# A change to a kernel

A Trainium2 kernel in raw Bass. Each change is traced through the code before it is run; then its result is given, and at the end why.

## The inputs

The reference program's inputs, by name, type and shape:

~~~text
L0_attn_x: float32 [32, 256, 128]
L0_attn_Wq: float32 [128, 128]
L0_attn_bq: float32 [128]
L0_attn_Wk: float32 [128, 128]
L0_attn_bk: float32 [128]
L0_attn_Wv: float32 [128, 128]
L0_attn_bv: float32 [128]
L0_attn_Wo: float32 [128, 128]
L0_attn_bo: float32 [128]
L0_attn_g: float32 [16]
L0_attn_Wg1: float32 [64, 128]
L0_attn_bg1: float32 [64]
L0_attn_Wg2: float32 [16, 64]
L0_attn_bg2: float32 [16]
L0_ffn_gate_w: float32 [128, 4]
L0_ffn_gate_b: float32 [4]
L0_ffn_dp_w1: float32 [128, 64]
L0_ffn_dp_b1: float32 [64]
L0_ffn_dp_w2: float32 [64, 1]
L0_ffn_dp_b2: float32 [1]
L0_ffn_ew1: float32 [4, 128, 256]
L0_ffn_eb1: float32 [4, 256]
L0_ffn_ew2: float32 [4, 256, 128]
L0_ffn_eb2: float32 [4, 128]
L0_c: float32 [32, 128]
L0_wmod: float32 [128, 768]
L1_attn_Wq: float32 [128, 128]
L1_attn_Wkv: float32 [128, 256]
L1_attn_Wo: float32 [128, 128]
L1_ffn_Wg: float32 [128, 8]
L1_ffn_bg: float32 [8]
L1_ffn_W1: float32 [8, 128, 512]
L1_ffn_b1: float32 [8, 512]
L1_ffn_W2: float32 [8, 512, 128]
L1_ffn_b2: float32 [8, 128]
L1_c: float32 [32, 128]
L1_wmod: float32 [128, 768]
~~~

## The kernel

This version passes the check below. Parts that the changes do not touch are left out, as marked.

~~~python
from contextlib import ExitStack
import concourse.bass as bass
from concourse import mybir
F32 = mybir.dt.float32
F16 = mybir.dt.float16
BF16 = mybir.dt.bfloat16
I32 = mybir.dt.int32
ALU = mybir.AluOpType
ACT = mybir.ActivationFunctionType
AX = mybir.AxisListType
B, T, D = 32, 256, 128
P = 128
TT = T // P
NT = B * TT
H, DH = 16, 8
HG = 4
NJ = H // HG
HID = 64
# ... lines 19 to 27 left out
CH = 8
# ... lines 29 to 32 left out
NX = [HID, E0 + HID, 0, E1]
NMOD = [(0, SA, CA), (0, SB, CB), (1, SA, CA), (1, SB, CB)]
def program(nc, a, out):
    ctx = ExitStack()
    with ctx:
        def sb(name, shape, dt=F32):
            return ctx.enter_context(nc.sbuf_tensor(name, shape, dt))
# ... lines 40 to 44 left out
        hT = sb("hT", [P, NT * P])
        rows = sb("rows", [P, B, D])
        modT = [sb(f"modT{l}", [P, 6, B]) for l in range(2)]
        wqkv = [sb(f"wqkv{l}", [P, 3 * D]) for l in range(2)]
        wo = [sb(f"wo{l}", [P, D]) for l in range(2)]
        bqkv = sb("bqkv", [P, 3 * D])
# ... lines 51 to 55 left out
        wg2 = sb("wg2", [HID, H])
        bg2 = sb("bg2", [B, H])
        gst = sb("gst", [B, H])
# ... lines 59 to 61 left out
        w2 = [sb("w2_0", [P, E0 * F0, D]), shared[:, half:2 * half].rearrange("p (e d) -> p e d", d=D)]
        b1 = [sb("b1_0", [P, E0 * F0]), sb("b1_1", [P, E1 * F1])]
        b2 = [sb("b2_0", [E0, D]), sb("b2_1", [E1, D])]
        logit = [sb("logit0", [P, NT, E0]), sb("logit1", [P, NT, E1])]
        comb = [sb("comb0", [P, NT, E0]), sb("comb1", [P, NT, E1])]
        zdp = sb("zdp", [P, NT, 1])
        gsum = sb("gsum", [HID, B])
        gateB = sb("gateB", [P, B, H])
        ident = sb("ident", [P, P])
# ... lines 71 to 76 stand in the diff
        ce = [sb(f"ce{l}", [P, B]) for l in range(2)]
        pt = sb("pt", [P, 4, 2, 512])
        free = pt[:].rearrange("p a b c -> p (a b c)")
        wmod = [free[:, l * 6 * D:(l + 1) * 6 * D] for l in range(2)]
        graw, gsign, gmag = [free[0:B, 12 * D + n * 4 * D:12 * D + (n + 1) * 4 * D].rearrange(
            "p (n d) -> p n d", n=4) for n in range(3)]
        gl = sb("gl", [B, H])
        gs = sb("gs", [B, H])
# ... lines 85 to 89 left out
        z = sb("z", [P, 2, TT, D])
        hcur = sb("hcur", [P, 2, T])
        xt = sb("xt", [P, 2, TT, HID + E0])
        rt = sb("rt", [P, NT, E1])
        rank = sb("rank", [P, NT, E1])
# ... lines 95 to 101 stand in the diff
        nt = sb("nt", [P, 2 * TT * H, 1])
        st = sb("st", [P, 2, TT * H, 4, DH], F16)
        qsT = sb("qsT", [P, NJ, T], F16)
        qz = shared[:, 0:HG * NJ * T].bitcast(F16).rearrange("p (b g j t) -> p b g j t", b=2, g=HG, j=NJ)
        ksT = sb("ksT", [P, 2, NJ, T], F16)
        vs = sb("vs", [P, 2, TT, H, 32])
        oT = sb("oT", [P, NJ, T])
        rs = sb("rs", [P, TT * H, 1])
        an = sb("an", [P, TT * H, DH])
        aT = sb("aT", [P, T])
        ao = sb("ao", [P, TT, D])
        mx = sb("mx", [P, TT, NJ, HG])
# ... lines 114 to 117 left out
        SP = [pb("SP0", [P, 2, 512]), pb("SP1", [P, 2, 512])]
        OP = pb("OP", [P, 2, 512])
        M = pb("M", [P, 2, 512])
        bank = [SP[0][:, 0, :], SP[0][:, 1, :], SP[1][:, 0, :], SP[1][:, 1, :],
                OP[:, 0, :], OP[:, 1, :], M[:, 0, :], M[:, 1, :]]
        g_dram = [nc.dram_tensor(f"g_dram{n}", (B, D), F32, kind="Internal").ap() for n in range(4)]
        gate_dram = nc.dram_tensor("gate_dram", (B, H), F32, kind="Internal").ap()
        phase_end = sem("phase_end")
# ... lines 126 to 130 left out
        idents = sem("idents")
        silu_e, silu_r = sem("silu_e"), sem("silu_r")
        mod_mm, mod_cp, g_mm, g_fin = sem("mod_mm"), sem("mod_cp"), sem("g_mm"), sem("g_fin")
        gl_mm, gl_in, gl_exp, gl_fin = sem("gl_mm"), sem("gl_in"), sem("gl_exp"), sem("gl_fin")
# ... lines 135 to 141 stand in the diff
        ENGINES = 5
        def phase(eng, n):
            eng.drain().then_inc(phase_end, 1)
            eng.wait_ge(phase_end, ENGINES * n)
        LOADS = [(wqkv[0], "wqkv0"), (wqkv[1], "wqkv1"), (wo[0], "wo0"), (wo[1], "wo1"),
                 (bqkv, "bqkv0"), (bo, "bo0"), (wx[0], "wx0"), (wx[1], "wx1"), (wx[3], "wx3"),
# ... lines 148 to 154 left out
        def _(sp):
# ... lines 156 to 186 left out
            with sp.Fori(0, NG) as g:
                sp.wait_ge(exp_s[1]["done"], g + 1)
                sp.dma_start(od[:, bass.ts(g, GT), :], x_sb[:, bass.ts(g, GT), :]).then_inc(y_out, 16)
            sp.wait_ge(y_out, 16 * NG)
# ... lines 191 to 196 stand in the diff
            pool.memset(ones[:], 1.0)
            pool.drain()
            pool.affine_select(out=ident[:], in_=ident[:], compare_op=ALU.not_equal, fill=1.0,
                               base=0, pattern=[[-1, P]], channel_multiplier=1)
# ... lines 201 to 205 left out
            pool.tensor_copy(ident16[:], ident[:])
            pool.tensor_copy(identb[:], ident[:])
            pool.memset(vs[:], 0.0)
            pool.memset(shared[:, 0:HG * NJ * T], 0.0)
            pool.drain()
            pool.memset(vs[:, :, :, :, DH:DH + 1], 1.0)
            pool.drain().then_inc(idents, 1)
            def keep(n):
# ... lines 214 to 230 stand in the diff
                        pool.tensor_tensor(nt[:], rn[:], rn[:], ALU.mult)
                        pool.drain()
                        pool.tensor_tensor(nt[:], nt[:], n2[:], ALU.mult)
                        pool.drain()
                        pool.tensor_scalar(nt[:], nt[:], -0.5, 1.5, ALU.mult, ALU.add)
                        pool.drain()
                        last = pool.tensor_tensor(rn[:], rn[:], nt[:], ALU.mult)
# ... lines 238 to 267 stand in the diff
                    if not first:
                        pool.wait_ge(s["done"], g - 1)
                        pool.wait_ge(s["cT"], g - 1)
                    pool.tensor_copy(ccur[l][:, par], comb[l][:, bass.ts(g, GT), :]).then_inc(s["c"], 1)
                one(0, 0, True)
                one(1, 1, True)
                with pool.Fori(1, NG // 2) as i:
# ... lines 275 to 296 left out
        def _(act):
# ... lines 298 to 302 left out
            def norm(n):
                s, (l, sh, sc) = norm_s[n], NMOD[n]
                def mod(b, par, first=False):
                    act.wait_ge(s["zT"], b + 1)
                    if not first:
                        act.wait_ge(s["hT"], b - 1)
                        if NX[n]:
                            act.wait_ge(s["x"], b - 1)
                    act.activation(hcur[:, par, :], bank[par][:, 0:T], ACT.Identity,
                                   bias=modT[l][:, sh, bass.ds(b, 1)],
                                   scale=modT[l][:, sc, bass.ds(b, 1)]).then_inc(s["h"], 1)
# ... lines 314 to 316 left out
                def one(b, par, first=False, lag=True):
                    mod(b, par, first)
                    if n == 0 and lag:
                        gelu(b - 1, 1 - par)
# ... lines 321 to 334 left out
            def attention(l):
                s = att_s[l]
                W = 512 if l == 0 else 384
                def prep(b, par, first=False):
                    n = 3 if l else 2
                    if not first:
                        act.wait_ge(s["qz"], b)
                    for i, dst in enumerate([qsT[:], ksT[:, par]]):
                        act.wait_ge(s["sT"], n * b + i + 1)
                        act.activation(dst.rearrange("p j t -> p (j t)"),
                                       M[:, i, :].bitcast(F16), ACT.Copy).then_inc(s["sE"], 1)
                def prep_again(b, par):
                    if l:
                        act.wait_ge(s["sT"], 3 * b + 3)
                        act.activation(qsT[:].rearrange("p j t -> p (j t)"),
                                       M[:, 0, :].bitcast(F16), ACT.Copy).then_inc(s["sE"], 1)
                def tail_o(b, first=False):
                    for i in range(2):
                        act.wait_ge(s["pv"], CH * b + 4 * i + 4)
                        act.activation(oT[:].rearrange("p j t -> p (j t)")[:, i * 512:i * 512 + 512],
# ... lines 355 to 361 stand in the diff
                        act.wait_ge(s["pv"], CH * b + u - 3)
                    act.activation(pt[:, u % 4, :, 0:W], SP[u % 2][:, :, 0:W], ACT.Exp,
                                   scale=SCALE).then_inc(s["exp"], 1)
                def one(b, par, first=False, tail=True, nxt=True):
                    if tail:
# ... lines 367 to 375 stand in the diff
                prep(0, 0, True)
                prep_again(0, 0)
                one(0, 0, True, tail=False)
                one(1, 1)
                with act.Fori(1, B // 2 - 1) as i:
# ... lines 381 to 383 left out
                one(B - 1, 1, nxt=False)
# ... lines 385 to 390 left out
                def one(g, par, first=False):
                    for e in range(E):
                        for f in range(F):
                            k = e * F + f
                            act.wait_ge(s["hid"], E * F * g + k + 1)
                            if f == 0 and not (first and par == 0 and e < 2):
                                act.wait_ge(s["y"], E * g + e - 1)
                            act.activation(hid[:, e % 2, f, :], bank[k % 4], ACT.Relu,
                                           bias=b1[l][:, k:k + 1]).then_inc(s["relu"], 1)
# ... lines 400 to 423 left out
        def _(dve):
# ... lines 425 to 431 left out
            for l in range(2):
                dve.tensor_tensor(ce[l][:], ce[l][:], cT[l][:], ALU.mult).then_inc(silu_r, 1)
# ... lines 434 to 437 left out
            for l in range(2):
                dve.tensor_scalar(modT[l][:, CA, :], modT[l][:, CA, :], 1.0, None, ALU.add)
                dve.tensor_scalar(modT[l][:, CB, :], modT[l][:, CB, :], 1.0, None, ALU.add).then_inc(mod_cp, 1)
# ... lines 441 to 443 left out
            flat = [v.rearrange("p n d -> p (n d)") for v in (graw, gsign, gmag)]
# ... lines 445 to 449 left out
            dve.scalar_tensor_tensor(flat[0], flat[1], -1.0, flat[2], ALU.add, ALU.mult).then_inc(g_fin, 1)
            def guess(y, x):
# ... lines 452 to 465 left out
            def norm(n):
# ... lines 467 to 488 left out
                def ln(b, par, first=False):
                    if not first:
                        dve.wait_ge(s["zT"], b - 1)
                    for t in range(TT):
                        k = bass.ds(2 * b + t, 1)
                        dve.tensor_scalar(z[:, par, t, :], x_sb[:, 2 * b + t, :], mean[:, k],
                                          rstd[:, k], ALU.subtract, ALU.mult).then_inc(s["z"], 1)
                def extra(b, par):
# ... lines 497 to 500 left out
                    src = bank[2 + par][:, 0:TT * nx].rearrange("p (t x) -> p t x", t=TT)
                    bias = bx[n][:].unsqueeze(1).to_broadcast([P, TT, nx])
                    if n == 3:
                        dve.tensor_tensor(logit[1][:, bass.ts(b, TT), :], src, bias, ALU.add).then_inc(s["xin"], 1)
                        return
                    dve.tensor_tensor(xt[:, par, :, 0:nx], src, bias, ALU.add).then_inc(s["xin"], 1)
# ... lines 507 to 514 left out
                def sums(b, par):
                    if n == 0:
                        dve.wait_ge(s["gmm"], b + 1)
                        dve.tensor_copy(gsum[:, bass.ds(b, 1)], bank[4 + par][0:HID, 0:1]).then_inc(s["gsum"], 1)
                def one(b, par, first=False, lag=1):
                    ln(b, par, first)
                    if lag:
                        extra(b - 1, 1 - par)
                    if lag > 1:
                        sums(b - 2, par)
# ... lines 525 to 534 left out
            dve.scalar_tensor_tensor(gl[:], bank[6][0:B, 0:H], 1.0 / T, bg2[:], ALU.mult, ALU.add).then_inc(gl_in, 1)
            dve.wait_ge(gl_exp, 1)
            dve.tensor_scalar(gl[:], gl[:], 1.0, None, ALU.add)
            dve.drain()
            dve.scalar_tensor_tensor(gs[:], gs[:], 1.0, gl[:], ALU.add, ALU.mult)
            dve.drain()
            dve.reciprocal(gs[:], gs[:]).then_inc(gl_fin, 1)
            dve.wait_ge(gate_in, 16)
            dve.wait_ge(row_in, 16)
# ... lines 544 to 568 stand in the diff
                        dve.drain()
                        dve.tensor_scalar(n2[:], n2[:], NORM_EPS ** 2, None, ALU.max)
# ... lines 571 to 577 stand in the diff
                        dve.drain()
                    if not first:
                        dve.wait_ge(s["sT"], (3 if l else 2) * b)
                    for w in range(2):
                        src = heads[:, w * TT * H:(w + 1) * TT * H, :]
                        hi = st[:, 0, :, 0:3:2, :] if w == 0 else st[:, 1, :, 0:2, :]
                        dve.tensor_copy(hi, src.unsqueeze(2).to_broadcast([P, TT * H, 2, DH]))
                    dve.drain()
                    for w in range(2):
                        src = heads[:, w * TT * H:(w + 1) * TT * H, :]
                        top = st[:, w, :, 0, :]
                        if l == 0:
                            lo = st[:, 0, :, 1:4:2, :] if w == 0 else st[:, 1, :, 2:4, :]
                            ins = dve.tensor_tensor(lo, src.unsqueeze(2).to_broadcast([P, TT * H, 2, DH]),
                                                    top.unsqueeze(2).to_broadcast([P, TT * H, 2, DH]), ALU.subtract)
                        else:
# ... lines 594 to 612 stand in the diff
                def prep_heads(b, par, first=False):
                    dve.wait_ge(s["sE"], 3 * b + 3 if l else 2 * b + 1)
                    if not first:
                        dve.wait_ge(s["score"], CH * (b - 1))
                    for g in range(HG):
# ... lines 618 to 642 stand in the diff
                        dve.drain()
                        dve.tensor_tensor(ao[:], ao[:], ga, ALU.mult)
                    else:
                        dve.tensor_tensor(ao[:], w, ga, ALU.mult)
# ... lines 647 to 678 stand in the diff
                dve.drain()
                if l == 0:
                    for k, (cut, op) in enumerate(K_CUTS):
                        dst = kt if k == 0 else rm
                        dve.tensor_scalar(dst[:], zdp[:], dpb2[:, 0:1], cut, ALU.add, op)
                        dve.drain()
                        if k:
                            dve.tensor_tensor(kt[:], kt[:], rm[:], ALU.add)
                            dve.drain()
                    dve.tensor_scalar(kt[:], kt[:], 1.0, None, ALU.add)
                L = logit[l]
                dve.tensor_reduce(rm[:], L[:], AX.X, ALU.max)
# ... lines 691 to 720 left out
            def experts(l, E, F):
                s = exp_s[l]
                def one(g, par):
                    dve.wait_ge(s["cT"], g + 1)
                    dve.tensor_copy(cTr[l][:], bank[7][0:E, :]).then_inc(s["cE"], 1)
                    dve.wait_ge(s["b2"], g + 1)
                    dve.tensor_copy(acc.rearrange("p t d -> p (t d)"), bank[6])
                    dve.drain()
                    for e in range(E):
                        dve.wait_ge(s["y"], E * g + e + 1)
                        for t in range(GT):
                            dve.scalar_tensor_tensor(acc[:, t, :], bank[4 + e % 2][:, t * D:(t + 1) * D],
                                                     ccur[l][:, par, t, e:e + 1], acc[:, t, :], ALU.mult, ALU.add)
                        dve.drain().then_inc(s["acc"], 1)
                    for k in range(2):
                        v = acc[:, 2 * k:2 * k + 2, :]
                        dve.tensor_tensor(v, v, rows[:, bass.ds(2 * g + k, 1), :].to_broadcast([P, TT, D]), ALU.mult)
                    dve.drain()
                    xs = x_sb[:, bass.ts(g, GT), :]
                    dve.tensor_tensor(xs, xs, acc, ALU.add).then_inc(s["done"], 1)
# ... lines 741 to 763 left out
        def _(pe):
            pe.wait_ge(idents, 1)
            pe.wait_ge(w_in, 16 * (len(FIRST) + len(LOADS)))
            for l in range(2):
                pe.wait_ge(silu_r, l + 1)
                for m in range(6):
                    last = pe.matmul(bank[l][:, m * B:(m + 1) * B], wmod[l][:, m * D:(m + 1) * D], ce[l][:],
                                     start=True, stop=True)
                last.then_inc(mod_mm, 1)
            for n in range(4):
                l, m = n // 2, (GA, GB)[n % 2]
                last = pe.matmul(bank[2][0:B, n * D:(n + 1) * D], ce[l][:], wmod[l][:, m * D:(m + 1) * D],
                                 start=True, stop=True)
            last.then_inc(g_mm, 1)
            pe.wait_ge(mod_cp, 2)
            pe.wait_ge(g_fin, 1)
            def norm(n):
                s = norm_s[n]
                def turn(b, par, first=False):
                    if not first:
                        pe.wait_ge(s["h"], b - 1)
                    for t in range(TT):
                        pe.wait_ge(s["z"], TT * b + t + 1)
                        last = pe.transpose(bank[par][:, t * P:(t + 1) * P], z[:, par, t, :], ident[:])
                    last.then_inc(s["zT"], 1)
                def project(b, par, first=False):
# ... lines 790 to 794 left out
                    for t in range(TT):
                        last = pe.matmul(bank[2 + par][:, t * NX[n]:(t + 1) * NX[n]],
                                         hcur[:, par, t * P:(t + 1) * P], wx[n][:], start=True, stop=True)
                    last.then_inc(s["x"], 1)
                def gate_sum(b, par, first=False):
# ... lines 800 to 804 left out
                    for t in range(TT):
                        last = pe.matmul(bank[4 + par][0:HID, 0:1], xt[:, par, t, 0:HID], ones[:],
                                         start=(t == 0), stop=(t == TT - 1))
                    last.then_inc(s["gmm"], 1)
# ... lines 809 to 817 left out
                with pe.Fori(2, B // 2) as i:
# ... lines 819 to 827 left out
            pe.matmul(bank[6][0:B, 0:H], gsum[:], wg2[:], start=True, stop=True).then_inc(gl_mm, 1)
            phase(pe, 1)
            def attention(l):
                s = att_s[l]
# ... lines 832 to 842 stand in the diff
                        for t in range(TT):
# ... lines 844 to 851 stand in the diff
                def prep_max(b, par, k):
                    if k == 0:
                        pe.wait_ge(s["sE"], per * b + 2)
                    if k >= 2:
                        pe.wait_ge(s["mred"], 12 * b + k - 1)
                    to, g = M[:, k % 2, :], k % 4
                    if k < 8:
                        v = to.rearrange("p (j k) -> p j k", j=2)
                        pe.matmul(v[:, :, P:T], identb[:], maskQ[:].unsqueeze(1).to_broadcast([P, 2, P]),
                                  start=True, stop=False, skip_group_check=True)
                        js, q0, kn = (2 * (k // 4), 2 * (k // 4) + 1), P, T
                    else:
                        v = to.rearrange("p (j k) -> p j k", j=4)
                        pe.matmul(v[:, :, :], identb[:], maskQ[:].unsqueeze(1).to_broadcast([P, 4, P]),
                                  start=True, stop=False, skip_group_check=True)
                        js, q0, kn = range(4), 0, P
                    for n, j in enumerate(js):
                        last = pe.matmul(v[:, n, :], qsT[32 * g:32 * g + 3 * DH, j, q0:q0 + P],
                                         ksT[32 * g:32 * g + 3 * DH, par, j, 0:kn], start=False, stop=True,
                                         skip_group_check=True, tile_position=(32 * g, 0))
                    last.then_inc(s["mfill"], 1)
                def prep_requeue(b):
                    pe.wait_ge(s["mrow"], b + 1)
                    turn_stack(b, 0, 0)
                def score(b, par, u, first=False):
                    if u == 0:
                        pe.wait_ge(s["sE"], per * b + 2)
                        pe.wait_ge(s["qz"], b + 1)
                    if not (first and u < 2):
                        pe.wait_ge(s["exp"], CH * b + u - 1)
                    j = u // 2
                    for i in range(2):
                        g = 2 * (u % 2) + i
                        to = SP[u % 2][:, i, :]
                        for k in range(TT):
                            q0 = P if (l and k) else 0
                            last = pe.matmul(to[:, k * T:k * T + T - q0],
                                             ksT[:, par, j, k * P:(k + 1) * P], qz[:, par, g, j, q0:T],
# ... lines 890 to 898 stand in the diff
                        for i in range(2):
                            g = 2 * (u % 2) + i
                            c = (j % 2) * T
                            last = pe.matmul(OP[32 * g:32 * g + 32, j // 2, c + q0:c + T],
                                             vs[:, par, k, HG * j + g, :],
                                             pt[:, u % 4, i, k * T:k * T + T - q0],
# ... lines 905 to 964 stand in the diff
                    for par in range(2):
                        one(2 * i + par, par)
# ... lines 967 to 973 stand in the diff
                s = exp_s[l]
                N = GT * P
                def weights(g, par):
                    pe.wait_ge(s["c"], g + 1)
                    for t in range(GT):
                        last = pe.transpose(bank[7][0:E, t * P:(t + 1) * P], ccur[l][:, par, t, :], ident[:])
                    last.then_inc(s["cT"], 1)
                def bias2(g, first):
# ... lines 982 to 984 left out
                    for t in range(GT):
                        last = pe.matmul(bank[6][:, t * D:(t + 1) * D], cTr[l][:, t * P:(t + 1) * P], b2[l][:],
                                         start=True, stop=True)
                    last.then_inc(s["b2"], 1)
# ... lines 989 to 995 left out
                def outputs(g, e, first):
# ... lines 997 to 999 left out
                    for t in range(GT):
                        for f in range(F):
                            last = pe.matmul(bank[4 + e % 2][:, t * D:(t + 1) * D],
                                             hid[:, e % 2, f, t * P:(t + 1) * P], w2[l][:, e * F + f, :],
                                             start=(f == 0), stop=(f == F - 1))
                    last.then_inc(s["y"], 1)
                def one(g, par, first=False):
                    weights(g, par)
                    for e in range(E):
                        hidden(g, e, first)
                        if e == 0:
                            bias2(g, first)
                        else:
                            outputs(g, e - 1, first)
                    outputs(g, E - 1, first)
# ... lines 1015 to 1076 left out
~~~

## The check

Each version is built for the chip and then run in the instruction-level simulator with its race detector on. The run must end, and the outputs must be finite and agree with the reference within bounds. A version can fail by a data race, a semaphore race, a deadlock, NaN or inf, wrong values, a read of memory that it has not written, or a refusal by the build. The simulator fills memory that was never written with NaN and refuses most reads of bytes that still belong to an earlier tile.

## Change 1, to the kernel above

~~~diff
--- before.py
+++ after.py
@@ -71,6 +71,7 @@
         ident16 = sb("ident16", [P, P], F16)
         identb = sb("identb", [P, P], BF16)
         ones = sb("ones", [P, 1])
+        spare = sb("spare", [P, CH])
         maskT = sb("maskT", [P, P], BF16)
         maskQ = sb("maskQ", [P, P], BF16)
         cT = [sb(f"cT{l}", [P, B]) for l in range(2)]
@@ -95,7 +96,8 @@
         rm = sb("rm", [P, NT, 1])
         kt = sb("kt", [P, NT, 1])
         ha = sb("ha", [P, T])
-        qk = sb("qk", [P, 2, TT, D])
+        qkv = sb("qkv", [P, 3, TT, D])
+        qk = qkv[:, 0:2]
         sq = sb("sq", [P, 2, TT, D])
         n2 = sb("n2", [P, 2 * TT * H, 1])
         rn = sb("rn", [P, 2 * TT * H, 1])
@@ -135,7 +137,7 @@
         def sems(kind, n, names):
             return {k: sem(f"{kind}{n}_{k}") for k in names.split()}
         norm_s = [sems("norm", n, "z zT h hT x xin gelu gmm gsum rexp") for n in range(4)]
-        att_s = [sems("att", l, "h proj sel qkv stack sT sE mfill mred mrow score exp pv o oT an aT aE wo x qz guess rn")
+        att_s = [sems("att", l, "h proj sel qkv stack sT sE mfill mred mrow score exp pv o oT an aT aE wo x qz guess rn vs")
                  for l in range(2)]
         exp_s = [sems("exp", l, "c cT cE hid relu y b2 acc done") for l in range(2)]
         block = ctx.enter_context(nc.Block())
@@ -191,6 +193,7 @@
             phase(sp, 8)
         @block.gpsimd
         def _(pool):
+            one_s = ones[:, 0:1].to_broadcast([P, T])
             pool.memset(ident[:], 0.0)
             pool.memset(maskT[:], 0.0)
             pool.memset(maskQ[:], 0.0)
@@ -214,17 +217,17 @@
                 s = norm_s[n]
                 def one(b, par):
                     pool.wait_ge(s["h"], b + 1)
-                    pool.tensor_scalar(hT[:, bass.ts(b, T)], hcur[:, par, :], 1.0, None,
+                    pool.tensor_tensor(hT[:, bass.ts(b, T)], hcur[:, par, :], one_s[:, 0:T],
                                        ALU.mult).then_inc(s["hT"], 1)
                 with pool.Fori(0, B // 2) as i:
                     for par in range(2):
                         one(2 * i + par, par)
             def attention(l):
                 s = att_s[l]
-                def one(b, first=False):
-                    if not first:
-                        pool.wait_ge(s["proj"], b)
-                    pool.tensor_scalar(ha[:], hT[:, bass.ts(b, T)], 1.0, None, ALU.mult).then_inc(s["h"], 1)
+                def fetch(b, first=False):
+                    if not first:
+                        pool.wait_ge(s["proj"], 2 * b)
+                    pool.tensor_tensor(ha[:], hT[:, bass.ts(b, T)], one_s[:, 0:T], ALU.mult).then_inc(s["h"], 1)
                 def newton(b):
                     pool.wait_ge(s["guess"], b + 1)
                     for k in range(3):
@@ -238,30 +241,47 @@
                         if k < 2:
                             pool.drain()
                     last.then_inc(s["rn"], 1)
+                def place_v(b, par, first=False):
+                    pool.wait_ge(s["qkv"], b + 1)
+                    if not first:
+                        pool.wait_ge(s["pv"], CH * (b - 1))
+                    v = qkv[:, 2].rearrange("p t (h d) -> p (t h) d", d=DH)
+                    pool.tensor_tensor(vs[:, par, :, :, 0:DH].rearrange("p t h d -> p (t h) d"), v, one_s[:, 0:T].rearrange("p (n d) -> p n d", d=DH),
+                                       ALU.mult).then_inc(s["vs"], 1)
                 def select(b, u):
                     pool.wait_ge(s["exp"], CH * b + u + 1)
+                    pool.tensor_tensor(spare[:, u:u + 1], ones[:], ones[:], ALU.mult)
                     for i in range(2):
                         diag = pt[:, u % 4, i, :].rearrange("p (k q) -> p k q", k=2)[:, :, 0:P]
                         last = pool.affine_select(out=diag, in_=diag, compare_op=ALU.is_ge, fill=0.0, base=0,
                                                   pattern=[[0, 2], [1, P]], channel_multiplier=-1)
                     last.then_inc(s["sel"], 1)
-                one(0, True)
-                one(1)
+                def one(b, par, first=False, ahead=3):
+                    if ahead >= 1:
+                        if l == 0:
+                            newton(b + 1)
+                        place_v(b + 1, 1 - par, first)
+                    if l:
+                        pool.drain()
+                        for u in range(CH):
+                            select(b, u)
+                    if ahead >= 3:
+                        fetch(b + 3)
+                fetch(0, True)
+                fetch(1)
                 if l == 0:
                     newton(0)
-                with pool.Fori(0, B - 2) as b:
-                    if l:
-                        for u in range(CH):
-                            select(b, u)
-                    one(b + 2)
-                    if l == 0:
-                        newton(b + 1)
-                if l == 0:
-                    newton(B - 1)
-                if l:
-                    for b in range(B - 2, B):
-                        for u in range(CH):
-                            select(b, u)
+                place_v(0, 0, True)
+                fetch(2)
+                one(0, 0, True)
+                one(1, 1)
+                with pool.Fori(1, B // 2 - 2) as i:
+                    for par in range(2):
+                        one(2 * i + par, par)
+                one(B - 4, 0)
+                one(B - 3, 1, ahead=2)
+                one(B - 2, 0, ahead=1)
+                one(B - 1, 1, ahead=0)
             def experts(l):
                 s = exp_s[l]
                 def one(g, par, first=False):
@@ -355,7 +375,7 @@
                                        OP[:, i, :], ACT.Copy).then_inc(s["o"], 1)
                 def tail_a(b):
                     act.wait_ge(s["aT"], b + 1)
-                    act.activation(aT[:], M[:, 0, 0:T], ACT.Copy).then_inc(s["aE"], 1)
+                    act.activation(aT[:], (OP[:, 1] if l else M[:, 0])[:, 0:T], ACT.Copy).then_inc(s["aE"], 1)
                 def exp(b, u, first=False):
                     act.wait_ge(s["score"], CH * b + u + 1)
                     if not (first and u < 4):
@@ -367,9 +387,9 @@
                         tail_o(b - 1)
                     for u in range(CH):
                         exp(b, u, first)
-                        if u == 3 and tail:
+                        if u == (3 if l else 2) and tail:
                             tail_a(b - 1)
-                        if u == (3 if l else 5) and nxt:
+                        if u == (1 if l else 6) and nxt:
                             prep(b + 1, 1 - par)
                     if nxt:
                         prep_again(b + 1, 1 - par)
@@ -544,25 +564,21 @@
             phase(dve, 1)
             def attention(l):
                 s = att_s[l]
-                def prep_qkv(b, par, first=False):
-                    dve.wait_ge(s["proj"], b + 1)
-                    if not first:
-                        dve.wait_ge(s["pv"], CH * (b - 1))
+                def prep_qkv(b, first=False):
+                    if not first:
+                        dve.wait_ge(s["vs"], b)
+                        dve.wait_ge(s["stack"], 2 * b)
                     for t in range(TT):
-                        src = M[:, t, 0:2 * D].rearrange("p (w d) -> p w d", w=2)
-                        v = M[:, t, 2 * D:3 * D].rearrange("p (h d) -> p h d", h=H)
+                        dve.wait_ge(s["proj"], 2 * b + t + 1)
+                        src = M[:, 1 - t if l else t, 0:3 * D].rearrange("p (w d) -> p w d", w=3)
                         if l == 0:
-                            dve.tensor_tensor(qk[:, :, t, :], src, bqkv[:, 0:2 * D].rearrange("p (w d) -> p w d", w=2),
+                            dve.tensor_tensor(qkv[:, :, t, :], src, bqkv[:].rearrange("p (w d) -> p w d", w=3),
                                               ALU.add)
-                            dve.tensor_tensor(vs[:, par, t, :, 0:DH], v,
-                                              bqkv[:, 2 * D:3 * D].rearrange("p (h d) -> p h d", h=H), ALU.add)
                         else:
-                            dve.tensor_copy(qk[:, :, t, :], src)
-                            dve.tensor_copy(vs[:, par, t, :, 0:DH], v)
+                            dve.tensor_copy(qkv[:, :, t, :], src)
                     dve.drain().then_inc(s["qkv"], 1)
-                    flat = qk[:].rearrange("p w t d -> p (w t d)")
-                    heads = qk[:].rearrange("p w t (h d) -> p (w t h) d", d=DH)
                     if l == 0:
+                        flat = qk.rearrange("p w t d -> p (w t d)")
                         dve.tensor_tensor(sq[:].rearrange("p w t d -> p (w t d)"), flat, flat, ALU.mult)
                         dve.drain()
                         dve.tensor_reduce(n2[:], sq[:].rearrange("p w t (h d) -> p (w t h) d", d=DH), AX.X, ALU.add)
@@ -571,7 +587,7 @@
                         dve.drain()
                         guess(rn[:, :, 0], n2[:, :, 0]).then_inc(s["guess"], 1)
                 def prep_split(b, first=False):
-                    heads = qk[:].rearrange("p w t (h d) -> p (w t h) d", d=DH)
+                    heads = qk.rearrange("p w t (h d) -> p (w t h) d", d=DH)
                     if l == 0:
                         dve.wait_ge(s["rn"], b + 1)
                         dve.tensor_tensor(heads, heads, rn[:].to_broadcast([P, 2 * TT * H, DH]), ALU.mult)
@@ -594,19 +610,13 @@
                             lo = st[:, 0, :, 1, :] if w == 0 else st[:, 1, :, 2, :]
                             ins = dve.tensor_tensor(lo, src, top, ALU.subtract)
                         ins.then_inc(s["stack"], 1)
-                def prep_max(b):
-                    for k in range(12):
-                        dve.wait_ge(s["mfill"], 12 * b + k + 1)
-                        if k < 8:
-                            jj, g = k // 4, k % 4
-                            dve.tensor_reduce(mx[:, 1, 2 * jj:2 * jj + 2, g:g + 1],
-                                              M[:, k % 2, :].rearrange("p (j k) -> p j k", j=2),
-                                              AX.X, ALU.max).then_inc(s["mred"], 1)
-                        else:
-                            g = k % 4
-                            dve.tensor_reduce(mx[:, 0, :, g:g + 1],
-                                              M[:, k % 2, :].rearrange("p (j k) -> p j k", j=4),
-                                              AX.X, ALU.max).then_inc(s["mred"], 1)
+                def prep_max(b, k):
+                    dve.wait_ge(s["mfill"], 12 * b + k + 1)
+                    jj, g = k // 4, k % 4
+                    to = mx[:, 1, 2 * jj:2 * jj + 2, g:g + 1] if k < 8 else mx[:, 0, :, g:g + 1]
+                    dve.tensor_reduce(to, M[:, k % 2, :].rearrange("p (j k) -> p j k", j=2 if k < 8 else 4),
+                                      AX.X, ALU.max).then_inc(s["mred"], 1)
+                def prep_row(b):
                     dve.drain()
                     dve.tensor_scalar(st[:, 0, :, 3, 0:1], mx[:].rearrange("p t j g -> p (t j g)").unsqueeze(2),
                                       -1.0 / MSHIFT, None, ALU.mult).then_inc(s["mrow"], 1)
@@ -618,25 +628,21 @@
                         rows32 = slice(32 * g, 32 * g + 32)
                         last = dve.tensor_copy(qz[rows32, par, g], qsT[rows32])
                     last.then_inc(s["qz"], 1)
-                def tail_n(b):
-                    dve.wait_ge(s["oT"], 2 * b + 2)
-                    for t in range(TT):
-                        o = M[:, t, :].rearrange("p (h c) -> p h c", c=32)
-                        dve.reciprocal(rs[:, t * H:(t + 1) * H, :], o[:, :, DH:DH + 1])
+                def tail_n(b, t):
+                    dve.wait_ge(s["oT"], 2 * b + t + 1)
+                    o = (OP[:, 1] if l else M[:, t]).rearrange("p (h c) -> p h c", c=32)
+                    r = rs[:, t * H:(t + 1) * H, :]
+                    dve.reciprocal(r, o[:, :, DH:DH + 1])
                     dve.drain()
                     if l == 0:
-                        dve.tensor_tensor(rs[:].rearrange("p (t h) o -> p t (h o)", t=TT),
-                                          rs[:].rearrange("p (t h) o -> p t (h o)", t=TT),
-                                          gateB[:, bass.ds(b, 1), :].to_broadcast([P, TT, H]), ALU.mult)
+                        dve.tensor_tensor(r.rearrange("p h o -> p o h"), r.rearrange("p h o -> p o h"),
+                                          gateB[:, bass.ds(b, 1), :], ALU.mult)
                         dve.drain()
-                    for t in range(TT):
-                        o = M[:, t, :].rearrange("p (h c) -> p h c", c=32)
-                        dve.tensor_tensor(an[:, t * H:(t + 1) * H, :], o[:, :, 0:DH],
-                                          rs[:, t * H:(t + 1) * H, :].to_broadcast([P, H, DH]),
-                                          ALU.mult).then_inc(s["an"], 1)
+                    dve.tensor_tensor(an[:, t * H:(t + 1) * H, :], o[:, :, 0:DH], r.to_broadcast([P, H, DH]),
+                                      ALU.mult).then_inc(s["an"], 1)
                 def tail_x(b):
                     dve.wait_ge(s["wo"], b + 1)
-                    w = M[:, 1, 0:TT * D].rearrange("p (t d) -> p t d", t=TT)
+                    w = (OP[:, 1, T:T + TT * D] if l else M[:, 1, 0:TT * D]).rearrange("p (t d) -> p t d", t=TT)
                     ga = rows[:, bass.ds(b, 1), :].to_broadcast([P, TT, D])
                     if l == 0:
                         dve.tensor_tensor(ao[:], w, bo[:].unsqueeze(1).to_broadcast([P, TT, D]), ALU.add)
@@ -647,32 +653,49 @@
                     dve.drain()
                     xs = x_sb[:, bass.ts(b, TT), :]
                     dve.tensor_tensor(xs, xs, ao[:], ALU.add).then_inc(s["x"], 1)
-                def one(b, par, tail=True, nxt=True, first=False):
-                    if nxt:
-                        prep_qkv(b + 1, 1 - par, first)
-                    if tail:
-                        tail_n(b - 1)
-                    if nxt:
-                        prep_split(b + 1)
-                    if tail:
-                        tail_x(b - 1)
-                    if nxt and l:
-                        prep_max(b + 1)
+                def one(b, par, tail=True, nxt=True, nxt2=True, first=False):
+                    if l == 0:
+                        if tail:
+                            tail_n(b - 1, 0)
+                            tail_n(b - 1, 1)
+                        if nxt:
+                            prep_split(b + 1)
+                        if tail:
+                            tail_x(b - 1)
+                    else:
+                        if nxt:
+                            prep_split(b + 1)
+                        if tail:
+                            tail_n(b - 1, 0)
+                            tail_n(b - 1, 1)
+                        for k in range(12):
+                            if k == 4 and tail:
+                                tail_x(b - 1)
+                            if nxt:
+                                prep_max(b + 1, k)
+                        if nxt:
+                            prep_row(b + 1)
+                    if nxt2:
+                        prep_qkv(b + 2)
                     if nxt:
                         prep_heads(b + 1, 1 - par, first)
-                prep_qkv(0, 0, True)
+                prep_qkv(0, True)
                 prep_split(0, True)
                 if l:
-                    prep_max(0)
+                    for k in range(12):
+                        prep_max(0, k)
+                    prep_row(0)
+                prep_qkv(1)
                 prep_heads(0, 0, True)
                 one(0, 0, tail=False, first=True)
                 one(1, 1)
                 with dve.Fori(1, B // 2 - 1) as i:
                     for par in range(2):
                         one(2 * i + par, par)
-                one(B - 2, 0)
-                one(B - 1, 1, nxt=False)
-                tail_n(B - 1)
+                one(B - 2, 0, nxt2=False)
+                one(B - 1, 1, nxt=False, nxt2=False)
+                tail_n(B - 1, 0)
+                tail_n(B - 1, 1)
                 tail_x(B - 1)
             def route(n, l, E):
                 s = norm_s[n]
@@ -832,11 +855,11 @@
                 per = 3 if l else 2
                 def prep_proj(b, first=False):
                     pe.wait_ge(s["h"], b + 1)
-                    if not first:
-                        pe.wait_ge(s["sE"], per * b)
                     for t in range(TT):
-                        last = pe.matmul(M[:, t, 0:3 * D], ha[:, t * P:(t + 1) * P], wqkv[l][:], start=True, stop=True)
-                    last.then_inc(s["proj"], 1)
+                        pe.matmul(M[:, 1 - t if l else t, 0:3 * D], ha[:, t * P:(t + 1) * P], wqkv[l][:],
+                                  start=True, stop=True).then_inc(s["proj"], 1)
+                        if l and t == 0 and not first:
+                            pe.wait_ge(s["sE"], 3 * b)
                 def turn_stack(b, w, bankno):
                     to = M[:, bankno, :].bitcast(F16)
                     for j in range(NJ):
@@ -844,8 +867,8 @@
                             src = st[:, w, t * H + j * HG:t * H + (j + 1) * HG].rearrange("p h r d -> p (h r d)")
                             last = pe.transpose(to[:, j * T + t * P:j * T + (t + 1) * P], src, ident16[:])
                     last.then_inc(s["sT"], 1)
-                def prep_turn(b):
-                    pe.wait_ge(s["qkv"], b + 1)
+                def prep_turn(b, drained):
+                    pe.wait_ge(s["qkv"], drained)
                     for w in range(2):
                         pe.wait_ge(s["stack"], 2 * b + w + 1)
                         turn_stack(b, w, w)
@@ -890,9 +913,13 @@
                                              start=True, stop=True)
                     last.then_inc(s["score"], 1)
                 def values(b, par, u, first=False):
+                    if u == 0:
+                        pe.wait_ge(s["vs"], b + 1)
                     pe.wait_ge(s["sel" if l else "exp"], CH * b + u + 1)
                     if not first and u % 4 == 0:
                         pe.wait_ge(s["o"], 2 * b + u // 4 - 1)
+                        if l and u:
+                            pe.wait_ge(s["x"], b)
                     j = u // 2
                     for k in range(TT):
                         q0 = P if (l and k) else 0
@@ -905,60 +932,89 @@
                                              start=(k == 0), stop=(k == TT - 1),
                                              skip_group_check=True, tile_position=(0, 32 * g))
                     last.then_inc(s["pv"], 1)
-                def tail_turn(b, drained):
-                    pe.wait_ge(s["o"], 2 * b + 2)
-                    pe.wait_ge(s["qkv"], drained)
-                    for t in range(TT):
-                        for j in range(NJ):
-                            last = pe.transpose(M[:, t, j * P:(j + 1) * P], oT[:, j, t * P:(t + 1) * P], ident[:])
-                        last.then_inc(s["oT"], 1)
+                def tail_turn(b, t):
+                    if t == 0:
+                        pe.wait_ge(s["o"], 2 * b + 2)
+                    if l and t:
+                        pe.wait_ge(s["an"], 2 * b + 1)
+                    to = OP[:, 1] if l else M[:, t]
+                    for j in range(NJ):
+                        last = pe.transpose(to[:, j * P:(j + 1) * P], oT[:, j, t * P:(t + 1) * P], ident[:])
+                    last.then_inc(s["oT"], 1)
                 def tail_an(b):
                     pe.wait_ge(s["an"], 2 * b + 2)
+                    to = OP[:, 1] if l else M[:, 0]
                     for t in range(TT):
-                        last = pe.transpose(M[:, 0, t * P:(t + 1) * P],
+                        last = pe.transpose(to[:, t * P:(t + 1) * P],
                                             an[:, t * H:(t + 1) * H, :].rearrange("p h d -> p (h d)"), ident[:])
                     last.then_inc(s["aT"], 1)
                 def tail_wo(b):
                     pe.wait_ge(s["aE"], b + 1)
+                    to = OP[:, 1, T:T + TT * D] if l else M[:, 1, 0:TT * D]
                     for t in range(TT):
-                        last = pe.matmul(M[:, 1, t * D:(t + 1) * D], aT[:, t * P:(t + 1) * P], wo[l][:],
+                        last = pe.matmul(to[:, t * D:(t + 1) * D], aT[:, t * P:(t + 1) * P], wo[l][:],
                                          start=True, stop=True)
                     last.then_inc(s["wo"], 1)
-                def one(b, par, first=False, tail=True, nxt=True, nxt2=True):
-                    fills = iter(range(12) if nxt and l else ())
-                    take = {4: 2, 5: 2, 6: 3, 7: 5}
+                def one0(b, par, first=False, tail=True, nxt=True, nxt2=True):
                     for u in range(CH):
                         score(b, par, u, first)
                         if tail and u == 0:
-                            tail_turn(b - 1, b + 2 if nxt else b + 1)
-                        if nxt2 and not l and u == 7:
-                            prep_proj(b + 2)
+                            pe.wait_ge(s["sE"], 2 * b + 2)
+                            tail_turn(b - 1, 0)
+                            tail_turn(b - 1, 1)
                         if u:
                             values(b, par, u - 1, first)
                         if tail and u == 2:
                             tail_an(b - 1)
                         if tail and u == 3:
                             tail_wo(b - 1)
-                        if nxt and u == (3 if l else 5):
+                        if nxt2 and u == 4:
+                            pe.wait_ge(s["sE"], 2 * b + 2)
                             if tail:
                                 pe.wait_ge(s["x"], b)
-                            prep_turn(b + 1)
-                        for _ in range(take.get(u, 0)):
-                            k = next(fills, None)
-                            if k is not None:
-                                prep_max(b + 1, 1 - par, k)
+                            prep_proj(b + 2)
+                        if nxt and u == 6:
+                            if tail:
+                                pe.wait_ge(s["x"], b)
+                            prep_turn(b + 1, b + 3 if nxt2 else b + 2)
                     values(b, par, CH - 1, first)
-                    if nxt and l:
+                def one1(b, par, first=False, tail=True, nxt=True, nxt2=True):
+                    for u in range(CH):
+                        score(b, par, u, first)
+                        if tail and u == 0:
+                            tail_turn(b - 1, 0)
+                        if tail and u == 2:
+                            tail_turn(b - 1, 1)
+                        if tail and u == 3:
+                            tail_an(b - 1)
+                        if tail and u == 4:
+                            tail_wo(b - 1)
+                        if nxt and u == 1:
+                            prep_turn(b + 1, b + 2)
+                        if u:
+                            values(b, par, u - 1, first)
+                        if nxt and u >= 2:
+                            prep_max(b + 1, 1 - par, 2 * u - 4)
+                            prep_max(b + 1, 1 - par, 2 * u - 3)
+                    values(b, par, CH - 1, first)
+                    if nxt:
                         prep_requeue(b + 1)
-                    if nxt2 and l:
+                    if nxt2:
+                        pe.wait_ge(s["mred"], 12 * (b + 2))
                         prep_proj(b + 2)
+                one = one1 if l else one0
                 prep_proj(0, True)
-                prep_turn(0)
-                if l:
+                if l == 0:
+                    pe.wait_ge(s["qkv"], 1)
+                    prep_proj(1)
+                    prep_turn(0, 2)
+                else:
+                    prep_turn(0, 1)
                     for k in range(12):
                         prep_max(0, 0, k)
                     prep_requeue(0)
-                prep_proj(1)
+                    pe.wait_ge(s["mred"], 12)
+                    prep_proj(1)
                 one(0, 0, True, tail=False)
                 one(1, 1)
                 with pe.Fori(1, B // 2 - 1) as i:
@@ -967,7 +1023,8 @@
                 one(B - 2, 0, nxt2=False)
                 one(B - 1, 1, nxt=False, nxt2=False)
                 pe.wait_ge(s["x"], B - 1)
-                tail_turn(B - 1, B)
+                tail_turn(B - 1, 0)
+                tail_turn(B - 1, 1)
                 tail_an(B - 1)
                 tail_wo(B - 1)
             def experts(l, E, F):
~~~

### Trace

1. Hunks in order.
 - `spare` [P, 8] is new; `qk` becomes a view of the new `qkv` [P,3,TT,D].
 - The attention semaphores gain `vs`.
 - Pool: `one_s` is a broadcast of `ones`. The copies into hT and ha become `tensor_tensor`. `place_v` fills `vs`, `select` also writes `spare`, and the order of `one` is new.
 - ACT: `tail_a` reads OP bank 1 in layer 1, and the places of `tail_a` and `prep` move.
 - DVE: `prep_qkv` runs two batches ahead and no longer writes `vs`; `prep_max`, `prep_row` and `tail_n` are split; `one` is reordered.
 - PE: `proj` counts two per batch, and in layer 1 with banks swapped; the tail moves to OP bank 1 in layer 1; there are separate `one0` and `one1`.

2. Operands. `one_s[:, 0:T].rearrange("p (n d) -> p n d", d=DH)` is [P,32,8] with step 0. The `vs` slice merges t (step 512) and h (step 32) to [P,32,8], and v merges to the same shape. All are fp32 SBUF, so Pool touches no PSUM. `ones` is filled by Pool's memset, then drained, before any use. `r.rearrange("p h o -> p o h")` is [P,1,16], as is `gateB[:, bass.ds(b, 1), :]`. SBUF growth is 1024 + 32 bytes per partition; the total cannot be formed.

3. Does `spare` race? Its column u is rewritten each batch, nobody reads it, and `pool.drain()` stands before each batch's selects. The writes are ordered.

4. Can `qkv` be overwritten while Pool reads v? `prep_qkv(b)` waits `s["vs"] >= b`, so place_v(0..b-1) have ended. It also waits `stack >= 2b`, so the split of b-1 has read q and k. `place_v(b)` waits `qkv >= b+1`, whose increment sits on a drain. For the `vs` buffer, place_v(2,0) waits pv >= 8, meaning batch 0 was read; place_v(1,1,True) is the first use of its parity. The reader `values` waits `vs >= b+1` at u=0. Closed both ways.

5. Is `ha` safe? `fetch(b)` waits `proj >= 2*b`, and both halves of b-1 count. PE waits `h >= b+1`. fetch(1) needs 2, fetch(2) needs 4, and fetch(31), from one(28), needs 62. Pool's loop runs i=1..13, batches 2..27, then 28 to 31; `ahead` 2, 1, 0 gives place_v(30), place_v(31), none. Counts match.

6. Layer 0 start. PE: proj(0), wait qkv 1, proj(1), then prep_turn(0,2). DVE: prep_qkv(0), split(0) waiting rn 1, prep_qkv(1) waiting vs 1 and proj 3 and 4. Pool: fetch 0, fetch 1, newton(0), place_v(0), fetch(2) at proj 4. Each wait is met by an earlier instruction elsewhere. prep_qkv(1) rewrites n2 and rn only after split(0) waited rn 1, so Pool's newton(0) is over.

7. Layer 0, PE batch b=2. u=0: sE >= 6 (batch 2's stacks left M), then tail_turn(1) fills M0 and M1. tail_an at u=2 waits an >= 4, so DVE has read both banks. ACT's tail_a follows exp 2, whose score was issued earlier. tail_wo at u=3 waits aE. At u=4 `x >= 2` frees M1, and aE freed M0; proj(4) needs h 5, from fetch(4) in Pool's one(1). At u=6 prep_turn(3, 5) waits qkv 5, which is prep_qkv(4) in DVE one(2), fed by proj 9 and 10 and by vs 4 from Pool's one(2). place_v(3) there needs pv 16, batches 0 and 1. ACT's prep(3) follows exp 6, whose score precedes prep_turn. No cycle.

8. Layer 0 end. Batch 30 has no proj; prep_turn(31, 32) needs qkv 32, given by prep_qkv(31) in DVE one(29). Batch 31's tail needs sE 64, met by batch 31's two copies. The final tail waits x >= 31.

9. Layer 1 start. proj(0) writes M1 and then M0, and DVE reads `1 - t`, so they agree. prep_turn(0,1), twelve fills, and requeue into M0 follow. Then `mred >= 12` frees M1; proj(1) writes M1, waits sE >= 3 (the requeued copy left M0) and writes M0. DVE does prep_qkv(1) after prep_row(0), then prep_heads(0) at sE 3. Is the bank read by DVE being written? DVE reads M1 on proj 3 while PE writes M0: different banks.

10. Layer 1, b=2, bank OP1. tail_turn(1,0) waits o >= 4, so both OP banks were copied. tail_turn(1,1) waits an >= 3: DVE's read of the first half is done. tail_an waits an >= 4 and writes columns 0..255; ACT reads them, and tail_wo waits aE >= 2 before columns 256..511. DVE's tail_x reads those after wo 2. `values` u=0..3 stay in OP0 (waiting o >= 3); u=4 first touches OP1 and waits o >= 4 and `x >= 2`. No overlap of two engines in OP1 remains. The Trainium skill's PSUM page says a first_mm clears a whole bank's bits in the quadrant, not data; the tail groups end before values 4 starts, so nothing is lost.

11. Does the interleave of fills deadlock? PE fills 0,1 at u=2, 2,3 at u=3, up to 10,11 at u=7: twelve. The first waits sE >= 11; ACT's prep(3) runs after exp 1, whose score precedes prep_turn at u=1. DVE takes k=0..3, then tail_x waiting wo, which PE issues at u=4 before fill 4. Fill 5 needs four reductions of this batch, which DVE did before tail_x. values(4) at u=5 waits x, which DVE reaches without a further fill. ACT's tail_a after exp 3 needs tail_an at u=3, ahead of values 2. Closed.

12. Do earlier readers survive ACT's earlier prep? qsT is overwritten after `qz >= b`, so prep_heads has copied it; ksT of the other parity was last read by scores of b-1, ahead of prep_turn on PE. The TensorE page states that matmuls complete in program order, so its `sT` covers those reads. `oT` is likewise covered by pv counts issued after tail_turn, and `an` by later oT counts.

13. Layer 1 Pool. place_v(b+1) needs qkv b+2, done by DVE in one(b-1). Selects follow exp. fetch(b+3) waits proj(b+2) at PE's end of b, which needs fetch(b+2) from the previous trip. No cycle. At the end, DVE's one(31) runs tail_n(30) and tail_x at k=4; the PE tail then uses an 63 and 64. ACT's closing lines are left out and are not in the diff.

14. No fault was found. The riskiest new access is the layer 1 tail in OP bank 1 beside `values`; the line that closes it is `pe.wait_ge(s["x"], b)` under `if l and u`. What remains open is the SBUF total and the omitted lines. The forecast is that the version passes.

Verdict before the run: it passes the check (chance of passing: 88 in 100).

### Result

The version passed the check.

## Why change 1 passed

A near version was refused by the build:

~~~text
AssertionError: tensor_tensor on nc.gpsimd: max with in0 dt.float32, in1 dt.float32 and out dt.float32 has no Pool-engine datapath: with a floating-point out the Pool engine runs only pow, or add, subtract and mult on floating-point inputs (neuron-cc: NCC_IBIR766 "the Pool engine only supports pow/add/subtract/mult for float TensorTensor", or NCC_IXCG966 / NCC_IXCG083 when in0 is a 32- or 64-bit integer); use nc.vector.tensor_tensor
  line 193, in program: @block.gpsimd
  line 295, in _: keep(0)
  line 222, in keep: one(2 * i + par, par)
  line 218, in one: pool.tensor_tensor(hT[:, bass.ts(b, T)], hcur[:, par, :], hcur[:, par, :],
~~~

From that version to this one (the hunks that bear on the fault; 2 others are left out):

~~~diff
--- before.py
+++ after.py
@@ -193,4 +194,5 @@
         @block.gpsimd
         def _(pool):
+            one_s = ones[:, 0:1].to_broadcast([P, T])
             pool.memset(ident[:], 0.0)
             pool.memset(maskT[:], 0.0)
@@ -216,6 +218,6 @@
                 def one(b, par):
                     pool.wait_ge(s["h"], b + 1)
-                    pool.tensor_tensor(hT[:, bass.ts(b, T)], hcur[:, par, :], hcur[:, par, :],
-                                       ALU.max).then_inc(s["hT"], 1)
+                    pool.tensor_tensor(hT[:, bass.ts(b, T)], hcur[:, par, :], one_s[:, 0:T],
+                                       ALU.mult).then_inc(s["hT"], 1)
                 with pool.Fori(0, B // 2) as i:
                     for par in range(2):
@@ -226,6 +228,5 @@
                     if not first:
                         pool.wait_ge(s["proj"], 2 * b)
-                    src = hT[:, bass.ts(b, T)]
-                    pool.tensor_tensor(ha[:], src, src, ALU.max).then_inc(s["h"], 1)
+                    pool.tensor_tensor(ha[:], hT[:, bass.ts(b, T)], one_s[:, 0:T], ALU.mult).then_inc(s["h"], 1)
                 def newton(b):
                     pool.wait_ge(s["guess"], b + 1)
@@ -246,9 +247,9 @@
                         pool.wait_ge(s["pv"], CH * (b - 1))
                     v = qkv[:, 2].rearrange("p t (h d) -> p (t h) d", d=DH)
-                    pool.tensor_tensor(vs[:, par, :, :, 0:DH].rearrange("p t h d -> p (t h) d"), v, v,
-                                       ALU.max).then_inc(s["vs"], 1)
+                    pool.tensor_tensor(vs[:, par, :, :, 0:DH].rearrange("p t h d -> p (t h) d"), v, one_s[:, 0:T].rearrange("p (n d) -> p n d", d=DH),
+                                       ALU.mult).then_inc(s["vs"], 1)
                 def select(b, u):
                     pool.wait_ge(s["exp"], CH * b + u + 1)
-                    pool.wait_ge(phase_end, ENGINES * 5)
+                    pool.tensor_tensor(spare[:, u:u + 1], ones[:], ones[:], ALU.mult)
                     for i in range(2):
                         diag = pt[:, u % 4, i, :].rearrange("p (k q) -> p k q", k=2)[:, :, 0:P]
~~~

The change has three copies run as `tensor_tensor` on the Pool engine: `hcur` to `hT` and `hT` to `ha`, which were `tensor_scalar` there, and v to `vs`, which the Vector engine wrote before. All are float32 in SBUF, so legality turns on the ALU op.

The near version wrote each as a maximum of a tensor with itself. The build refused the first one met, `hT` inside `keep(0)`. By the message, with a floating-point output the Pool engine runs only pow, or add, subtract and mult on floating-point inputs. The `ha` and v copies used the same `ALU.max`; the build stopped before them, so their refusal is not run, though the stated rule covers both.

This version multiplies by `one_s = ones[:, 0:1].to_broadcast([P, T])` with `ALU.mult`, which is on the allowed list. `pool.memset(ones[:], 1.0)` and the `pool.drain()` after it come before any use, so each product equals its input.

The rule comes from the message; the Trainium skill advises VectorE for elementwise work.

Ordering holds separately: `pe.wait_ge(s["x"], b)` under `if l and u` keeps the layer 1 tail and `values` apart in OP bank 1, and `dve.wait_ge(s["vs"], b)` keeps the v part of `qkv` from early overwrite. The simulator pass covers those orders, not the chip.

The trace in hindsight. The forecast was right. Steps 4, 10 and 11 carried it: the `vs` and `pv` counts, the `an` 3 and 4 waits with `x >= 2` in OP bank 1, and twelve fills with the `x` wait met before fill 4 is reduced. Step 2 checked shapes, dtype and memory of the new Pool operands but never asked whether the op is allowed, which is where the near version failed. The pass settles the SBUF total left open in steps 2 and 14. Step 13 set aside ACT's closing lines, which are left out and unchanged.

To carry over. When a copy on the Pool engine is rewritten as a floating-point `tensor_tensor`, check the ALU op against pow, add, subtract and mult as well as shapes and memory; a `max` of a tensor with itself is refused, while `mult` by a filled ones tensor builds.
